# A change to a kernel

A Trainium2 kernel in raw Bass. Each change is traced through the code before it is run; then its result is given, and at the end why.

## The inputs

From the reference program:

~~~python
kernel_name = 'mk_flamingo_gated_d2_seqx_r8_b63ef2'
~~~

The reference program's inputs, by name, type and shape:

~~~text
x: float32 [8, 256, 256]
ctx_2048: float32 [8, 64, 256]
g_xattn: float32 [2]
g_ffn: float32 [2]
L0_xattn_Wq: float32 [256, 256]
L0_xattn_Wg: float32 [256, 256]
L0_xattn_bg: float32 [256]
L0_xattn_Wkv: float32 [512, 256]
L0_xattn_Wo: float32 [256, 256]
L0_ffn_router_w: float32 [8, 256]
L0_ffn_w_gate: float32 [8, 256, 176]
L0_ffn_w_up: float32 [8, 256, 176]
L0_ffn_w_down: float32 [8, 176, 256]
L0_ffn_sw_gate: float32 [256, 704]
L0_ffn_sw_up: float32 [256, 704]
L0_ffn_sw_down: float32 [704, 256]
L0_ffn_shared_gate_w: float32 [256]
L1_xattn_Wq: float32 [256, 256]
L1_xattn_bq: float32 [256]
L1_xattn_Wkv: float32 [256, 512]
L1_xattn_bkv: float32 [512]
L1_xattn_Wp: float32 [256, 256]
L1_xattn_bp: float32 [256]
L1_ffn_router_w: float32 [16, 256]
L1_ffn_gate_w: float32 [16, 176, 256]
L1_ffn_up_w: float32 [16, 176, 256]
L1_ffn_down_w: float32 [16, 256, 176]
L1_ffn_shared_gate_w: float32 [704, 256]
L1_ffn_shared_up_w: float32 [704, 256]
L1_ffn_shared_down_w: float32 [256, 704]
L1_ffn_se_gate_w: float32 [1, 256]
~~~

## The kernel

This version passes the check below. Parts that the changes do not touch are left out, as marked.

~~~python
import math
from contextlib import ExitStack
import concourse.bass as bass
from concourse import mybir
F32 = mybir.dt.float32
F16 = mybir.dt.float16
I16 = mybir.dt.int16
I32 = mybir.dt.int32
U32 = mybir.dt.uint32
ACT = mybir.ActivationFunctionType
ALU = mybir.AluOpType
AX = mybir.AxisListType.X
P = 128
D = 256
# ... lines 15 to 26 left out
def gated_flamingo(nc, a, out):
# ... lines 28 to 50 left out
    with ExitStack() as ctx:
# ... lines 52 to 55 left out
        PS = ctx.enter_context(nc.psum_tensor("PS", [P, 8, 512], F32))
# ... lines 57 to 158 left out
                fn(0, s)
            if rounds > 0:
                with eng.Fori(0, rounds) as i:
                    for s in range(unroll):
                        fn(i * unroll, lead + s)
            for s in range(lead + rounds * unroll, total):
                fn(0, s)
        def at_least(eng, s, base, n):
            if isinstance(base, int) and base + n <= 0:
                return
            assert isinstance(base, int) or n > 0, "a wait on a register's value has to be positive"
            if isinstance(s, Count):
                s, n = s.sem, n + s.start
            if isinstance(base, int):
                if base + n > 0:
                    eng.wait_ge(s, base + n)
            else:
                eng.wait_ge(s, base + n)
        def meet(eng, n):
            eng.drain().then_inc(phase, 1)
            eng.wait_ge(phase, 3 * n)
        brow32 = xnf[0:LO_ROW + 1, 0:3, :]
        brow_hi = xnf[0:LO_ROW + 1, 4:6, :].rearrange("p t d -> p (t d)").bitcast(F16)[:, 0:3 * D].rearrange("p (n d) -> p n d", d=D)
        w0f, w1f, ctxf = reg32[:, 0:2560], reg32[:, 2560:4608], reg32[:, 4608:5632]
        w0v = w0f.rearrange("p (c n) -> p c n", c=C)
        W0_PARTS = (slice(2 * D, 4 * D), slice(0, 2 * D), slice(4 * D, 5 * D))
        w1v = w1f.rearrange("p (c n) -> p c n", c=C)
        rwf = [reg32[:, 5632:5632 + C * 9], reg32[:, 5664:5664 + C * 17]]
        def inside(base, s, lo, hi):
            return not isinstance(base, int) or lo <= base + s < hi
        def bc(ap, n):
            return ap.unsqueeze(len(ap.shape)).broadcast_to(list(ap.shape) + [n])
        kv_ps = sem("kv_ps"); kv_parts = sem("kv_parts"); kv_k = sem("kv_k"); kv_kh = sem("kv_kh")
        kv_kl = sem("kv_kl"); sum_ps = sem("sum_ps"); sum_f = sem("sum_f"); sum_hi = sem("sum_hi")
        nm_ready = sem("nm_ready"); rows_ready = sem("rows_ready")
        a_xn = sem("a_xn"); a_xT = sem("a_xT"); a_xh = sem("a_xh"); a_xl = sem("a_xl"); a_qg = sem("a_qg")
        a_act = sem("a_act"); a_phi = sem("a_phi"); a_phih = sem("a_phih"); a_phil = sem("a_phil")
        a_nd = sem("a_nd"); a_og = sem("a_og"); a_ogT = sem("a_ogT"); a_ogh = sem("a_ogh")
        a_ogl = sem("a_ogl"); a_out = sem("a_out"); a_x = sem("a_x")
        la_e, la_r, la_phi, la_att, la_og = (low32[:, i] for i in range(5))
        la_t = (low32[:, 5], low32[:, 6])
        la_z = sm[:, 0:2, :]
        la_x = [(wkh[:, 2 * u], wkh[:, 2 * u + 1]) for u in range(2)]
        la_ph, la_pl, la_oh, la_ol = (wkh[:, 4 + i] for i in range(4))
        def stats(*tiles):
            nc.vector.drain()
            for n, t in enumerate(tiles):
                nc.vector.bn_stats(bst[:, n, :], x_sb[:, t, :])
            nc.vector.drain()
            for n, t in enumerate(tiles):
                nc.vector.bn_aggr(mv[:, t, :], bst[:, n, :])
        def stats_end(first, end):
            nc.vector.drain()
            nc.vector.tensor_scalar(ve[:, first:end], mv[:, first:end, 1], LN_EPS, None, ALU.add).then_inc(stats_ready, 1)
        EARLY = LATE = 4
        ADD_STEPS = (3, 3, 5, 5, 9, 9, 10, 11, 11, 12, 14, 15, 15, 16, 17, 18)
        PAIRS_LEAD, LAST_PAIRS = 2, NT + 3
        STATS_STEPS = {4: (0, 1), 6: (2, 3), 10: (4, 5), 16: (6, 7), 19: (8, 9, 10, 11)}
        def mm3(out_, lhs, rhs, more=False, begun=False):
            for c in range(C):
                for n, (i, j) in enumerate(HL):
                    last = nc.tensor.matmul(out_, lhs(i, c), rhs(j, c), start=(c == 0 and n == 0 and not begun),
                                            stop=(c == C - 1 and n == 2 and not more))
            return last
        def bias_rows(out_, rows, skip=False):
            return nc.tensor.matmul(out_, ones_h[:, :], rows, start=False, stop=True, skip_group_check=skip)
        KSH = SFULL + 1
        BLK = T // 512
        NSH = BLK * KSH
        HALF = KSH
        HR = 4
        def both(name, *first):
            s = sem(name)
            return Count(s, 0), Count(s, first[0])
        r_xn = both("r_xn", NT // 2)
        r_xT = both("r_xT", NT // 2)
        r_xh = both("r_xh", NT // 2)
        r_xl = both("r_xl", NT // 2)
        r_lg = both("r_lg", NT // 2)
        r_lgc = both("r_lgc", NT // 2)
# ... lines 239 to 245 stand in the diff
            return next(i + 1 for i, end in enumerate(NM_ENDS[l]) if 2 * j < end)
        r_shift = both("r_shift", 1)
        r_exp = both("r_exp", 1)
        r_sel = both("r_sel", 1)
        r_wd = both("r_wd", 1)
        r_count = both("r_count", 1)
        r_past = both("r_past", 1)
        r_texp = both("r_texp", 1)
        r_slots = both("r_slots", 1)
        r_rows = both("r_rows", TOPK[0])
        r_list = both("r_list", 1)
        r_numbers = both("r_numbers", 1)
        r_ids = both("r_ids", 1)
        r_place = both("r_place", 1)
        r_tiles = both("r_tiles", 1)
        stored = both("stored", 16 * (NT // 2))
        wstored = both("wstored", 32)
        s_gu = both("s_gu", NSH)
        s_silu = both("s_silu", NSH)
        s_h = both("s_h", NSH)
        s_hh = both("s_hh", NSH)
        s_hl = both("s_hl", NSH)
        s_d = both("s_d", NSH)
        s_accr = both("s_accr", BLK)
        e_xT = both("e_xT", NG[0])
        e_xh = both("e_xh", NG[0])
        e_xl = both("e_xl", NG[0])
        e_gu = both("e_gu", NG[0])
        e_silu = both("e_silu", NG[0])
        e_h = both("e_h", NG[0])
        e_hT = both("e_hT", NG[0])
        e_hh = both("e_hh", NG[0])
        e_hl = both("e_hl", NG[0])
        e_d = both("e_d", NG[0])
        e_y = both("e_y", NG[0])
        XR = (4, 8)
        CR = 4
        e_ld = list(zip(*(both(f"e_ld{u}", 32 * len(range(u, NG[0], XR[0])) if u < XR[0] else 0) for u in range(XR[1]))))
        e_st = list(zip(*(both(f"e_st{u}", 16 * len(range(u, NG[0], 2))) for u in range(2))))
        c_ld, pair_ld = (list(w) for w in zip(*(both(f"c_ld{r}", 16 * TOPK[0] * NT // CR) for r in range(CR))))
        pair_ld += [Count(sem(f"pair_ld{m}"), 0) for m in range(CR, 2 * CR)]
        PAIR_SEMS = len(pair_ld)
        c_used = both("c_used", NT)
        xnf_flat = xnf[:, :, :].rearrange("p t d -> p (t d)")
        wqp32 = wqp[:, :, :, :].rearrange("p h c n -> p (h c n)").bitcast(F32)
        xg = [[w[:, 2 * PK[l] * u:2 * PK[l] * (u + 1)].rearrange("p (r d) -> p r d", d=PK[l]) for w, places in
               ((xnf_flat, min(XR[l], NT * D // (2 * PK[l]))), (wqp32, 1)) for u in range(places)][:XR[l]] for l in range(2)]
        onehot_r = xnf_flat.bitcast(F16).rearrange("p (k r t) -> p k r t", k=4, t=NT)
        onehot_c = [w0_as_f32.bitcast(F16)[:, 0:TOPK[l] * NT * NS[l]].rearrange("p (k j t) -> p k j t", k=TOPK[l], t=NT)
                    for l in range(2)]
        numbers = [w.rearrange("p (r t) -> p r t", t=NT) for w in
                   (region[:, half - 5120:half - 5120 + P * NT], ctxT[:, :, :, :].rearrange("p h c n -> p (h c n)"))]
        yb = [w0_as_f32[:, 512 * u:512 * (u + 1)] for u in range(2)]
        expert_of = [w0_as_f32[:, 1024:1024 + NS[l] * E[l]].rearrange("p (j e) -> p j e", e=E[l]) for l in range(2)]
        FIRST_ROWS = EXP_COLS // 2 - 7 * 4 * D
        yr = [reg32[:, first:first + 4 * D].rearrange("p (t k d) -> p t k d", k=TOPK[0], d=D)
              for first in (*range(FIRST_ROWS, EXP_COLS // 2, 4 * D), half // 2)]
        GU_PLACES = E[1] * 4 * EG // 2 // D
        first_place = [*range(0, 2 * NT, 2), *range(GU_PLACES, GU_PLACES + 2 * NT - 2, 2), 2 * NT]
        y_pair = [reg32[:, n * D:(n + 2) * D].rearrange("p (t d) -> p t d", d=D) for n in first_place]
        past_ready = sem("past_ready")
        table_zeroed = sem("table_zeroed")
        wv = [sm[:, 12 + u, 0:2] for u in range(2)]
        wtmp = [bst2[:, u, :, :] for u in range(2)]
        def token_rows(ap, t, n, cols):
            r = t * P + (P if t >= NT // 2 else 0)
            return ap[r:r + n * P, cols].rearrange("(n p) d -> p n d", p=P)
        CHOICES = 1
        FRONT_FROM = (0, 1)
        LIST_STEP = tuple(CHOICES + k + 4 for k in TOPK)
        FIRST_STEPS = tuple(max(HALF + 2, n + 1) for n in LIST_STEP)
        def route_turn(pe, l, k):
            j = PAIR_ORDER[l][k]
            at_least(pe, r_xn[l], 0, k + 1)
            at_least(pe, r_xd[l], 0, k + 1)
            at_least(pe, r_xl[l], 0, k - 1)
            for c in range(C):
                for i in range(2):
                    last = nc.tensor.transpose(PS[:, TURN_BANKS[l][k % 2], c * TB + i * P:c * TB + (i + 1) * P],
                                               xnf[:, 2 * j + i, c * P:(c + 1) * P], idf[:, :])
# ... lines 326 to 366 left out
        def route_high(act, l, k):
            j = PAIR_ORDER[l][k]
            at_least(act, r_xT[l], 0, k + 1)
            nc.scalar.activation(xnT[:, 0, :, j * TB:(j + 1) * TB],
                                 PS[:, TURN_BANKS[l][k % 2], :].rearrange("p (c n) -> p c n", c=C), ACT.Copy).then_inc(r_xh[l].sem, 1)
# ... lines 372 to 390 left out
        def route_low(dve, l, k):
            j = PAIR_ORDER[l][k]
            at_least(dve, r_xh[l], 0, k + 1)
            nc.vector.tensor_tensor(xnT[:, 1, :, j * TB:(j + 1) * TB],
                                    PS[:, TURN_BANKS[l][k % 2], :].rearrange("p (c n) -> p c n", c=C),
# ... lines 396 to 825 left out
                nc.vector.scalar_tensor_tensor(wk1[0:r, 2 + u, :], up, 1 / SW, wk1[0:r, u, :],
                                               ALU.mult, ALU.mult).then_inc(s_h[l].sem, 1)
            def shared_low(s):
                u, r = s % 2, (P if s % KSH < SFULL else SREM)
                at_least(dve, s_hh[l], 0, s + 1)
                at_least(dve, s_d[l], 0, s + 1 - HR)
                low = wkh[:, HR + s % HR, :] if r == P else wkh[SREM:2 * SREM, s % HR, :]
                nc.vector.tensor_tensor(low, wk1[0:r, 2 + u, :], wkh[0:r, s % HR, :],
                                        ALU.subtract).then_inc(s_hl[l].sem, 1)
            for s in range(max(HALF + 3, FIRST_STEPS[l])):
                if s == HALF + 2:
                    shared_out(0)
                route_part_dve(dve, l, s)
                if s < HALF:
                    shared_product(s)
                if 1 <= s < HALF + 1:
                    shared_low(s - 1)
            def low_x(base, s):
                at_least(dve, e_xh[l], base, s + 1)
                nc.vector.tensor_tensor(wkh[:, 2 * (s % 2) + 1, :], PS[:, 4 + s % 2, :], wkh[:, 2 * (s % 2), :],
                                        ALU.subtract).then_inc(e_xl[l].sem, 1)
                j = slice(2 * (base + s), 2 * (base + s) + 2) if isinstance(base, int) else bass.ds(base * 2 + 2 * s, 2)
                v = s % 2
                nc.vector.tensor_tensor(wtmp[v][:, :, 0:n_], xg[l][s % XR[l]][:, :, D:D + n_], expert_of[l][:, j, :], ALU.mult)
                dve.drain()
                nc.vector.tensor_reduce(wv[v], wtmp[v][:, :, 0:n_], AX, ALU.add)
                dve.drain()
            def group(base, s):
                u = s % 2
                if inside(base, s, 0, NG[l] - 1):
                    low_x(base, s + 1)
                if inside(base, s, 0, NG[l]):
                    at_least(dve, e_silu[l], base, s + 1)
                    for n in range(2):
                        last = nc.vector.scalar_tensor_tensor(wk1[:, 2 + u, n * EI:(n + 1) * EI], PS[:, 2 * u + n, EI:EG],
                                                              wv[u][:, n:n + 1], wk1[:, u, n * EI:(n + 1) * EI],
                                                              ALU.mult, ALU.mult)
                    last.then_inc(e_h[l].sem, 1)
                if inside(base, s, 1, NG[l] + 1):
                    at_least(dve, e_hh[l], base, s)
                    nc.vector.tensor_tensor(wkh[:, 7 - 2 * u, 0:2 * P], PS[:, 6, 0:2 * P], wkh[:, 6 - 2 * u, 0:2 * P],
                                            ALU.subtract)
                    nc.vector.tensor_tensor(wkh[LOW_AT:LOW_AT + EREM, 6 - 2 * u, 2 * P:4 * P], PS[0:EREM, 6, 2 * P:4 * P],
                                            wkh[0:EREM, 6 - 2 * u, 2 * P:4 * P], ALU.subtract).then_inc(e_hl[l].sem, 1)
                if inside(base, s, 2, NG[l] + 2):
                    at_least(dve, e_d[l], base, s - 1)
                    at_least(dve, e_st[l][u], base * 8, 16 * ((s - 2) // 2))
                    nc.vector.tensor_copy(yb[u], PS[:, 7, :]).then_inc(e_y[l].sem, 1)
            nc.vector.memset(wkh[LOW_AT - 32:LOW_AT, 4::2, 2 * P:4 * P], 0.0)
            dve.drain()
            low_x(0, 0)
            steps(dve, NG[l] + 2, XR[l], XR[l], 3, group)
            for s in range(HALF, NSH + 3):
                i = s - HALF
                if i >= KSH + 2 and (s - 2) % KSH == 0:
                    shared_out((s - 2) // KSH - 1)
                if s < NSH:
                    shared_product(s)
                if l == 0:
                    ahead_dve(dve, i)
                if HALF + 1 <= s < NSH + 1:
                    shared_low(s - 1)
                for n in range(NT):
                    if l == 0 and i == ADD_STEPS[n]:
                        combine(n // 2, n % 2)
                if l == 1 and i <= LAST_PAIRS:
                    combine_pairs(i)
                if l == 0 and i in STATS_STEPS:
                    stats(*STATS_STEPS[i])
                    if EARLY - 1 in STATS_STEPS[i]:
                        stats_end(0, EARLY)
                    if NT - LATE - 1 in STATS_STEPS[i]:
                        stats_end(EARLY, NT - LATE)
        p_v = sem("p_v"); p_vq = sem("p_vq"); p_vT = sem("p_vT"); p_sv = sem("p_sv"); p_wh = sem("p_wh")
        p_k = sem("p_k"); p_kq = sem("p_kq"); p_kT = sem("p_kT"); p_kd = sem("p_kd"); p_kpad = sem("p_kpad"); p_kf = sem("p_kf"); p_ks = sem("p_ks")
        q_xn = sem("q_xn"); q_xT = sem("q_xT"); q_xh = sem("q_xh"); q_xl = sem("q_xl"); q_ps = sem("q_ps")
        q_frac = sem("q_frac"); q_int = sem("q_int"); q_T = sem("q_T"); q_ready = sem("q_ready")
        h_qk = sem("h_qk"); h_max = sem("h_max"); h_exp = sem("h_exp")
        h_pT = [sem(f"h_pT{u}") for u in range(4)]; h_pv = sem("h_pv")
        o_norm = sem("o_norm"); o_T = sem("o_T"); o_hi = sem("o_hi"); o_lo = sem("o_lo"); o_y = sem("o_y"); o_x = sem("o_x")
# ... lines 906 to 912 stand in the diff
                eng.wait_ge(h_pT[n % 4], 16 * (n // 4 + 1))
        GROUPS = NT // 2
        GSTEPS = 2 * PAIRS
        q_row = q_t = xn32[:, 0:2 * D]
        q_hl = xn32[:, 4 * D:6 * D].bitcast(F16).rearrange("p (h n) -> p h n", h=2)
        small = slotv
        q_ic = xn32[:, 8 * D:16 * D].bitcast(F16).rearrange("p (t n) -> p t n", t=2)[:, :, 0:4 * D]
        q_i = q_ic.rearrange("p t (h i d) -> p t h i d", i=4, d=HD)
        o_n = [xn32[:, 2 * D:4 * D], wk1[:, 3, :]]
        q_s = small[:, 2:4, :]
        o_sum = [small[:, 6 + u] for u in range(2)]
        h_nb = [small[:, 10 + u, 0:2] for u in range(3)]
        h_any = [wk1[:, u // 2, u % 2 * (CTX // 2):(u % 2 + 1) * (CTX // 2)].bitcast(F16) for u in range(6)]
        q_iT = [w.bitcast(F16).rearrange("p (g n) -> p g n", n=P) for w in
                (*(xnf[:, 12 + 2 * u:14 + 2 * u, :].rearrange("p t d -> p (t d)") for u in range(2)), xn32[:, 10 * D:12 * D])]
        h_h = [wkh[:, 2 * u:2 * u + 2].rearrange("p a b -> p (a b)") for u in range(4)] + \
            [xnf[:, 2 * u:2 * u + 2, :].rearrange("p t d -> p (t d)").bitcast(F16) for u in range(4)]
        h_p, h_T = h_h[0::2], h_h[1::2]
        h_count = [p_.bitcast(I16) for p_ in h_p]
        k_store = xnf[:, 4:12, :].rearrange("p t d -> p (t d)").bitcast(F16)
        k_rows = [k_store[:, 8 * P * t:8 * P * (t + 1)] for t in range(KT)]
        kf = xnf[:, 12:16, :].rearrange("p t d -> p (t d)")
        def values_pe_products(pe):
            pe.wait_ge(lo_done, 5)
            for m in range(C):
                last = mm3(PS[:, 6 + m, :], lambda i, c: wkv[:, i, c, D + m * P:D + (m + 1) * P],
                           lambda j, c: ctxT[:, j, c, :])
            last.then_inc(p_v, 1)
        v_bank = PS[:, 7, :].bitcast(F16).rearrange("p (m t n) -> p m t n", m=C, t=KT)
        v_rows = [wk1[:, m, 0:CTX // 2].bitcast(F16) for m in range(C)]
        vf = [xnf[:, 8 + 2 * m:10 + 2 * m, :].rearrange("p r d -> p (r d)") for m in range(C)]
        def values_pe_transposes(pe):
            pe.wait_ge(p_vq, 1)
            for m in range(C):
                for t in range(KT):
                    last = nc.tensor.transpose(v_bank[:, m, t], v_rows[m][:, t * P:(t + 1) * P], idh[:, :])
            last.then_inc(p_vT, 1)
        def values_act_weights(act):
            act.wait_ge(p_sv, 1)
            for c in range(C):
                last = nc.scalar.activation(wqp[:, 0, c, D:2 * D], w1v[:, c, 3 * D:4 * D], ACT.Copy,
                                            scale=svw[:, c:c + 1])
            last.then_inc(p_wh, 1)
        def values_act_copies(act):
            act.wait_ge(p_vT, 1)
            for l in range(2):
                act.wait_ge(zeroed[l], 16)
            for m in range(C):
                nc.scalar.activation(Vi[:, :, m * P:(m + 1) * P], v_bank[:, m], ACT.Copy)
        def values_dve_scales(dve):
            dve.wait_ge(p_v, 1)
            for m in range(C):
                nc.vector.tensor_scalar(vf[m], PS[:, 6 + m, :], 1 / SW, bv[:, m:m + 1], ALU.mult, ALU.add)
            dve.drain()
            for m in range(C):
                nc.vector.tensor_reduce(sv[:, m:m + 1], vf[m], AX, ALU.max, apply_absolute_value=True)
            dve.drain()
            nc.vector.tensor_scalar(sv[:, :], sv[:, :], 1 / 127.0, 1e-8, ALU.mult, ALU.max)
            dve.drain()
            nc.vector.tensor_scalar(svw[:, :], sv[:, :], SW * 128.0, None, ALU.mult).then_inc(p_sv, 1)
            nc.vector.reciprocal(sm[:, 7, 0:C], sv[:, :])
        def values_dve_integers(dve):
            dve.drain()
            for m in range(C):
                nc.vector.tensor_scalar(vf[m], vf[m], sm[:, 7, m:m + 1], MAGIC, ALU.mult, ALU.add)
            dve.drain()
            for m in range(C):
                last = nc.vector.tensor_scalar(v_rows[m], vf[m], -MAGIC, None, ALU.add)
            last.then_inc(p_vq, 1)
        def values_dve_weights(dve):
            dve.wait_ge(p_wh, 1)
            for c in range(C):
                nc.vector.scalar_tensor_tensor(wqp[:, 1, c, D:2 * D], w1v[:, c, 3 * D:4 * D], svw[:, c:c + 1],
                                               wqp[:, 0, c, D:2 * D], ALU.mult, ALU.subtract)
        def keys_pe_products(pe, j):
            if j > 0:
                pe.wait_ge(p_kf, j)
            for t in (2 * j, 2 * j + 1):
                bank = PS[:, 7, t % 2 * D:(t % 2 + 1) * D]
                for c in range(C):
                    for n, (i, h) in enumerate(HL):
                        nc.tensor.matmul(bank, ctxT[:, i, c, t * P:(t + 1) * P], wkv[:, h, c, 0:D],
                                         start=(t % 2 == 0 and c == 0 and n == 0), stop=False, skip_group_check=True)
                last = bias_rows(bank, brow[:, BK, :], skip=True)
            last.then_inc(p_k, 1)
        def keys_act_rows(act, j):
            act.wait_ge(p_k, j + 1)
            nc.scalar.activation(kf[:, 2 * j * D:2 * (j + 1) * D], PS[:, 7, :], ACT.Copy).then_inc(p_kf, 1)
        def keys_dve_scales(dve, j):
            s_, r_ = sm[:, 8 + 2 * j:10 + 2 * j, :], sm[:, 4 + 2 * j:6 + 2 * j, :]
            dve.wait_ge(p_kf, j + 1)
            nc.vector.tensor_reduce(s_, kf[:, 2 * j * D:2 * (j + 1) * D].rearrange("p (t h d) -> p t h d", h=HEADS, d=HD),
                                    AX, ALU.max, apply_absolute_value=True)
            dve.drain()
            nc.vector.tensor_scalar(s_, s_, 1.0 / SW / 127.0, 1e-8, ALU.mult, ALU.max)
            dve.drain()
            nc.vector.reciprocal(r_, s_)
            dve.drain()
            nc.vector.tensor_scalar(r_, r_, 1.0 / SW, None, ALU.mult).then_inc(p_ks, 1)
        def keys_pe_transposes(pe, t):
            if t == 0:
                pe.wait_ge(p_kf, 2)
            else:
                pe.wait_ge(p_kd, t)
            pe.wait_ge(p_kq, t // 2 + 1)
            for g in range(PAIRS):
                last = nc.tensor.transpose(PS[:, 7, :].bitcast(F16)[:, g * P:(g + 1) * P],
                                           k_rows[t][:, g * P:(g + 1) * P], idh[:, :])
            last.then_inc(p_kT, 1)
        def keys_act(act, t):
            act.wait_ge(p_kT, t + 1)
            for i in range(2):
                last = nc.scalar.activation(kT[i][:, :, t * P:(t + 1) * P],
                                            PS[:, 7, i * 256:(i + 1) * 256].bitcast(F16)
                                            .rearrange("p (g n) -> p g n", n=P), ACT.Copy, scale=-1.0)
            last.then_inc(p_kd, 1)
        KEY_PARTS, KEYS_AT = 12, 3
        def keys_apart(act, n):
            def clear(w):
                w = w.rearrange("p g (a n) -> p (g a) n", n=P)
                r = w.shape[0]
                return nc.scalar.activation(w, ones_h[0:r, :].unsqueeze(1).broadcast_to([r, w.shape[1], P]), ACT.Copy, scale=0.0)
            if n == 0:
                at_least(act, p_kd, 0, KT)
                for u in range(2):
                    at_least(act, e_st[0][u], 0, 16 * len(range(u, NG[0], 2)))
            g = 2 * (n % 4)
            even = kT[g // 4][:, g % 4:g % 4 + 2, :]
            if n < 4:
                last = nc.scalar.activation(kT_odd[P // 2:P, g:g + 2, :], even[P // 2:P], ACT.Copy)
            elif n < 8:
                last = clear(kT_odd[0:P // 2, g:g + 2, :])
            else:
                last = clear(even[P // 2:P])
            if n == KEY_PARTS - 1:
                last.then_inc(p_kpad, 1)
        def deviations_dve(dve, n, first, end):
# ... lines 1050 to 1057 stand in the diff
            at_least(pe, q_ready, 0, 2 * G)
            for n in range(4):
                last = nc.tensor.transpose(q_bank[:, n * P:(n + 1) * P], q_row[:, n * P:(n + 1) * P], idf[:, :])
            last.then_inc(q_xT, 1)
        def query_products(pe, G, j):
            at_least(pe, q_xl, 0, G + 1)
            out_ = q_bank[:, j * D:(j + 1) * D]
            mm3(out_, lambda i, c: q_hl[:, i, (2 * j + c) * P:(2 * j + c + 1) * P],
                lambda i, c: wqp[:, i, c, 0:D], more=True)
            last = bias_rows(out_, brow[:, BQ, :])
            if j == 1:
# ... lines 1069 to 1074 stand in the diff
                last = nc.tensor.transpose(q_bank.bitcast(F16)[:, g * P:(g + 1) * P],
                                           q_ic[:, t % 2, g * P:(g + 1) * P], idh[:, :])
            last.then_inc(q_T, 1)
        def queries_act(act, G):
            at_least(act, q_xT, 0, G + 1)
            at_least(act, q_ps, 0, G)
            nc.scalar.activation(q_hl[:, 0, :], q_bank, ACT.Copy).then_inc(q_xh, 1)
        def query_copies(act, t):
            at_least(act, q_T, 0, t + 1)
            at_least(act, h_qk, 0, 2 * (t - 2) * PAIRS)
            nc.scalar.activation(q_iT[t % 3].rearrange("p g n -> p (g n)"), q_bank.bitcast(F16),
                                 ACT.Copy).then_inc(q_ready, 1)
        def queries_low(dve, G):
            at_least(dve, q_xh, 0, G + 1)
            at_least(dve, q_ps, 0, G)
            nc.vector.tensor_tensor(q_hl[:, 1, :], q_bank, q_hl[:, 0, :], ALU.subtract).then_inc(q_xl, 1)
        q4 = q_bank.rearrange(heads2, h=HEADS, d=HD)
        def query_largest(dve, G):
            at_least(dve, q_ps, 0, G + 1)
            at_least(dve, q_int, 0, 2 * G)
            nc.vector.tensor_reduce(q_s, q4, AX, ALU.max, apply_absolute_value=True)
        def query_scales(dve, G):
            dve.drain()
            nc.vector.tensor_scalar(q_s, q_s, 0.25 / SW / 127.0, 1e-8, ALU.mult, ALU.max)
            dve.drain()
            nc.vector.reciprocal(small[:, 0:2, :], q_s)
        def query_fractions(dve, G):
            dve.drain()
            nc.vector.tensor_tensor(q_t.rearrange(heads2, h=HEADS, d=HD), q4, bc(small[:, 0:2, :], HD),
                                    ALU.mult).then_inc(q_frac, 1)
        def ahead_pe(pe, i):
            if i == 9:
                at_least(pe, e_y[0], 0, NG[0])
                queries_pe(pe, 0)
            if i == 11:
                for j in range(2):
                    query_products(pe, 0, j)
            if i == 14:
                query_transposes(pe, 0)
        def ahead_act(act, i):
            if i == 9:
                queries_act(act, 0)
            if i == 14:
                query_copies(act, 0)
            if KEYS_AT <= i < KEYS_AT + KEY_PARTS:
                keys_apart(act, i - KEYS_AT)
        def ahead_dve(dve, i):
            if i == 8:
                deviations_dve(dve, 3, 0, EARLY)
            if i == 7:
                nc.vector.memset(q_i[:, :, :, 3, :], 0.0)
            if i == 10:
                queries_low(dve, 0)
            if i == 12:
# ... lines 1129 to 1142 stand in the diff
                if pair == 0:
                    at_least(pe, q_ready, 0, t + 1)
                for h in range(2):
                    at_least(pe, h_exp, 0, 2 * s + h + 1 - LB)
                    keys = kT_odd[:, pair, :] if h else kT[pair // 4][:, pair % 4, :]
                    nc.tensor.matmul(PS[:, (2 * s + h) % LB, :], q_iT[t % 3][:, pair, :], keys, start=True, stop=True).then_inc(h_qk, 1)
            def weighted(s):
# ... lines 1150 to 1158 stand in the diff
                        last = nc.tensor.matmul(w_bank[t % 2][:, head * HD:(head + 1) * HD],
                                                h_T[s % 4][:, (h * KT + k) * P:(h * KT + k + 1) * P],
                                                Vi[:, k, head * HD:(head + 1) * HD], start=(k == 0), stop=(k == KT - 1))
# ... lines 1162 to 1168 stand in the diff
            def project(o, j):
                at_least(pe, o_lo, 0, o + 1)
                out_ = o_bank[:, j * D:(j + 1) * D]
                mm3(out_, lambda i, c: o_hl[:, i, (2 * j + c) * P:(2 * j + c + 1) * P],
                    lambda i, c: wqp[:, i, c, D:2 * D], more=True)
                last = bias_rows(out_, brow[:, BP, :])
                if j == 1:
                    last.then_inc(o_y, 1)
            at_least(pe, s_h[0], 0, NSH)
            pe.wait_ge(p_kpad, 1)
            for s in range(AHEAD):
                logits(s)
            at_least(pe, s_accr[0], 0, BLK)
# ... lines 1182 to 1189 stand in the diff
                if G is not None:
                    queries_pe(pe, G)
                for j in range(2):
                    G = query_step(s, PRODUCTS + j)
                    if G is not None:
                        query_products(pe, G, j)
                    G = query_step(s, BACK + 2 * j)
                    if G is not None:
                        query_transposes(pe, 2 * G + j)
                o = output_step(s, 5)
                if o is not None:
                    output_transposes(o)
                for j in range(2):
                    o = output_step(s, 8 + j)
                    if o is not None:
                        project(o, j)
            for k in range(BEHIND):
                weighted(NQ - BEHIND + k)
                if k < 3:
                    route_turn(pe, 1, k)
                if 1 <= k:
                    route_logits(pe, 1, k - 1)
            last_ = GROUPS - 1
            output_transposes(last_)
            route_turn(pe, 1, 3)
            route_turn(pe, 1, 4)
            project(last_, 0)
            project(last_, 1)
            route_logits(pe, 1, 3)
            route_turn(pe, 1, 5)
            route_logits(pe, 1, 4)
            route_turn(pe, 1, 6)
            pe.wait_ge(shared_ready[1], 1)
            shared_gate_up(pe, 1, 0)
            route_turn(pe, 1, 7)
            for k in range(5, NT // 2):
                route_logits(pe, 1, k)
        def attn1_act(act):
            def exponentials(s):
                u, pair, v = s % 3, s % PAIRS, (s // PAIRS) % 2
                wait_transposed(act, s - 4)
                if s == 2:
                    at_least(act, c_used[0], 0, NT)
                for h in range(2):
                    head = 2 * pair + h
                    at_least(act, h_max, 0, 2 * s + h + 1)
                    nc.scalar.activation(h_count[s % 4][:, h * CTX:(h + 1) * CTX], PS[:, (2 * s + h) % LB, :], ACT.Exp, scale=-1.0, bias=h_nb[u][:, h:h + 1],
                                         accum_out=o_sum[v][:, head:head + 1]).then_inc(h_exp, 1)
            def output_high(o):
                at_least(act, o_T, 0, o + 1)
                at_least(act, o_y, 0, o)
                nc.scalar.activation(o_hl[:, 0, :], o_bank, ACT.Copy, scale=FRAC).then_inc(o_hi, 1)
            at_least(act, s_hl[0], 0, NSH)
            at_least(act, s_d[0], 0, NSH)
            for s in range(NQ):
                t, pair = s // PAIRS, s % PAIRS
                exponentials(s)
                if s == 1:
                    query_copies(act, 1)
                G = query_step(s, HIGH_Q)
                if G is not None:
                    queries_act(act, G)
                for j in range(2):
                    G = query_step(s, COPIES + 2 * j)
                    if G is not None:
                        query_copies(act, 2 * G + j)
                o = output_step(s, 6)
                if o is not None:
                    output_high(o)
            route_even(act, 1, 0)
            route_even(act, 1, 1)
            route_high(act, 1, 0)
            route_even(act, 1, 2)
            route_high(act, 1, 1)
            at_least(act, h_pv, 0, NQ)
            route_even(act, 1, 3)
            route_high(act, 1, 2)
            route_even(act, 1, 4)
            output_high(GROUPS - 1)
            route_high(act, 1, 3)
# ... lines 1270 to 1276 left out
        def attn1_dve(dve):
            def maxima(s):
                at_least(dve, h_exp, 0, 2 * (s - 3) + 2)
                for h in range(2):
                    at_least(dve, h_qk, 0, 2 * s + h + 1)
                    nc.vector.tensor_scalar(h_any[(2 * s + h) % 6], PS[:, (2 * s + h) % LB, :], LEVELS, None, ALU.add, ALU.min,
                                            accum_out=h_nb[s % 3][:, h:h + 1]).then_inc(h_max, 1)
            def normalised(t):
                at_least(dve, h_pv, 0, (t + 1) * PAIRS)
# ... lines 1286 to 1288 left out
                nc.vector.tensor_tensor(o_n[t // 2 % 2][:, t % 2 * D:(t % 2 + 1) * D].rearrange("p (h d) -> p h d", d=HD),
                                        w_bank[t % 2].rearrange("p (h d) -> p h d", d=HD), bc(small[:, 4], HD),
                                        ALU.mult).then_inc(o_norm, 1)
            def output_low(o):
                at_least(dve, o_hi, 0, o + 1)
                at_least(dve, o_y, 0, o)
                nc.vector.scalar_tensor_tensor(o_hl[:, 1, :], o_bank, FRAC, o_hl[:, 0, :],
                                               ALU.mult, ALU.subtract).then_inc(o_lo, 1)
            def update(o):
                at_least(dve, o_y, 0, o + 1)
                xt = x_sb[:, 2 * o:2 * o + 2, :].rearrange("p t d -> p (t d)")
                nc.vector.scalar_tensor_tensor(xt, o_bank, tgw[:, 1:2], xt, ALU.mult, ALU.add).then_inc(o_x, 1)
            for s in range(NQ):
                t, pair = s // PAIRS, s % PAIRS
# ... lines 1303 to 1312 left out
                if pair == BEHIND + 1 and 1 <= t <= NT:
                    normalised(t - 1)
                G = query_step(s, LOW_Q)
                if G is not None:
                    queries_low(dve, G)
                G = query_step(s, LARGEST)
                if G is not None:
                    query_largest(dve, G)
                G = query_step(s, SCALES)
                if G is not None:
                    query_scales(dve, G)
                G = query_step(s, FRACTIONS)
# ... lines 1325 to 1353 left out
            output_low(GROUPS - 1)
# ... lines 1355 to 1360 left out
            update(GROUPS - 1)
# ... lines 1362 to 1424 left out
        def split_turn(s):
            free = [r for r in range(NQ) if all(query_step(r, j) is None for j in (ROWS, *range(PARTS, PARTS + 4)))]
# ... lines 1427 to 1569 left out
        def query_integers(pl, t):
# ... lines 1571 to 1573 left out
            at_least(pl, q_frac, 0, t // 2 + 1)
# ... lines 1575 to 1604 left out
        def attn1_pool(pl, inverse_deviation):
            for s in range(NQ):
# ... lines 1607 to 1615 left out
                G = query_step(s, ROWS)
# ... lines 1617 to 1622 left out
                for j in range(2):
                    G = query_step(s, PARTS + 2 * j)
                    if G is not None:
                        query_integers(pl, 2 * G + j)
                    G = query_step(s, PARTS + 1 + 2 * j)
# ... lines 1628 to 2045 left out
~~~

## The check

Each version is built for the chip and then run in the instruction-level simulator with its race detector on. The run must end, and the outputs must be finite and agree with the reference within bounds. A version can fail by a data race, a semaphore race, a deadlock, NaN or inf, wrong values, a read of memory that it has not written, or a refusal by the build. The simulator fills memory that was never written with NaN and refuses most reads of bytes that still belong to an earlier tile.

## Change 1, to the kernel above

~~~diff
--- before.py
+++ after.py
@@ -239,7 +239,7 @@
         r_xd = both("r_xd", NT // 2)
         r_nm = both("r_nm", 1)
         PAIR_ORDER = (tuple(range(NT // 2)), (4, 5, 6, 0, 1, 2, 3, 7))
-        TURN_BANKS = ((0, 1), (4, 7))
+        TURN_BANKS = ((0, 1), (4, 5))
         NM_ENDS = ((NT,), (NT - 4, NT - 2, NT))
         NM_STEP = HEADS * (NT // 2 - 1) - 1
         def scale_of(l, j):
@@ -906,7 +906,7 @@
         PAIRS = HEADS // 2
         NQ = NT * PAIRS
         LATE_STEPS = (20, 36)
-        AHEAD, BEHIND, LB = 2, 4, 5
+        AHEAD, BEHIND, LB = 2, 4, 6
         STEPS = NQ + 2 * PAIRS
         def wait_transposed(eng, n):
             if n >= 0:
@@ -1050,8 +1050,8 @@
             dve.wait_ge(rstd_ready, n)
             nc.vector.scalar_tensor_tensor(nmr[:, first:end], mv[:, first:end, 0], -1.0, rstd[:, first:end],
                                            ALU.mult, ALU.mult).then_inc(nm_ready, 1)
-        o_bank, q_bank = PS[:, 5, :], PS[:, 7, :]
-        w_bank = PS[:, 6, 0:D], PS[:, 5, 0:D]
+        o_bank = q_bank = PS[:, 7, :]
+        w_bank = PS[:, 6, 0:D], PS[:, 6, D:2 * D]
         heads2 = "p (t h d) -> p t h d"
         def queries_pe(pe, G):
             at_least(pe, q_xn, 0, G + 1)
@@ -1069,6 +1069,7 @@
                 last.then_inc(q_ps, 1)
         def query_transposes(pe, t):
             at_least(pe, q_int, 0, t + 1)
+            at_least(pe, o_x, 0, t // 2 - 1)
             if t % 2:
                 at_least(pe, q_ready, 0, t)
             for g in range(PAIRS):
@@ -1129,14 +1130,18 @@
                 query_largest(dve, 0)
                 query_scales(dve, 0)
                 query_fractions(dve, 0)
-        ROWS, TO_PE, HIGH_Q, LOW_Q, PRODUCTS, LARGEST, SCALES, FRACTIONS, PARTS, BACK, COPIES = 0, 0, 2, 4, 4, 7, 8, 9, 11, 12, 13
+        ROWS, TO_PE, HIGH_Q, LOW_Q, PRODUCTS, LARGEST, SCALES, FRACTIONS, PARTS, BACK, COPIES = 0, 0, 1, 3, 3, 6, 6, 7, 9, 12, 13
         def chain_start(G):
-            return max((GSTEPS - 1) * (G - 1), GSTEPS * (G - 1) - 3)
+            return max((GSTEPS - 1) * (G - 1), GSTEPS * (G - 1) - 2)
         def query_step(s, job):
             return next((G for G in range(1, GROUPS) if chain_start(G) + job == s), None)
         def output_step(s, j):
             o = s // GSTEPS - 1
             return o if s % GSTEPS == j and o >= 0 else None
+        def weighted_at(w):
+            if w > 0 and w % PAIRS == 0:
+                return ()
+            return (w - 1, w) if w > 1 and w % PAIRS == 1 else (w,) if w >= 0 else ()
         def attn1_pe(pe):
             def logits(s):
                 t, pair = s // PAIRS, s % PAIRS
@@ -1150,9 +1155,7 @@
                 t, pair = s // PAIRS, s % PAIRS
                 wait_transposed(pe, s)
                 if pair == 0:
-                    at_least(pe, o_norm, 0, t - 1)
-                    if t % 2:
-                        at_least(pe, o_x, 0, t // 2)
+                    at_least(pe, o_norm, 0, t)
                 for h in range(2):
                     head = 2 * pair + h
                     for k in range(KT):
@@ -1162,7 +1165,7 @@
                 last.then_inc(h_pv, 1)
             def output_transposes(o):
                 at_least(pe, o_norm, 0, 2 * o + 2)
-                at_least(pe, o_x, 0, o)
+                at_least(pe, q_frac, 0, min(o + 3, GROUPS))
                 for n in range(4):
                     last = nc.tensor.transpose(o_bank[:, n * P:(n + 1) * P], o_n[o % 2][:, n * P:(n + 1) * P], idf[:, :])
                 last.then_inc(o_T, 1)
@@ -1182,8 +1185,8 @@
             for s in range(NQ):
                 if s + AHEAD < NQ:
                     logits(s + AHEAD)
-                if s >= BEHIND:
-                    weighted(s - BEHIND)
+                for w in weighted_at(s - BEHIND):
+                    weighted(w)
                 if s == 0:
                     query_transposes(pe, 1)
                 G = query_step(s, TO_PE)
~~~

### Trace

1. The diff, in order.
 - `TURN_BANKS` for layer 1 goes from (4, 7) to (4, 5).
 - `LB` 5 to 6: logits rotate over PSUM banks 0-5.
 - `o_bank` and `q_bank` are both bank 7; the `w_bank` halves both lie in bank 6.
 - `query_transposes` gains a wait on `o_x`.
 - Query job offsets move; `chain_start` uses -2 instead of -3.
 - `weighted_at` is new: it defers the first weighted step of each tile after the first by one step.
 - `weighted` waits on `o_norm >= t`; its `o_x` wait goes.
 - `output_transposes` trades `o_x >= o` for `q_frac >= min(o+3, GROUPS)`.
 - The PE loop calls `weighted` through `weighted_at`.

2. Sizes: `q_bank.bitcast(F16)` holds 1024 columns in `PAIRS` blocks of 128, so PAIRS = 8. `xnf` use gives NT = 16, hence NQ = 128, GROUPS = 8, GSTEPS = 16.

3. Logits rotation. Index n = 2s+h reuses the bank of n-6. The wait is `h_exp >= 2s+h+1-LB` = n-5, exactly the exponential of n-6. For s=3, h=0: n=6, bank 0, `h_exp >= 1`. For s=127: n=254, bank 2, needs 249. The exponential itself waits `h_max`, so the DVE read is finished too. Bank 5 is first written by `logits(2)` in step 0, after `s_accr >= BLK`, `s_h >= NSH` and the earlier `e_y >= NG` wait. The printed expert users of banks 4 and 5 are finished by then. The rotation closes.

4. `weighted_at` coverage. w=0 gives (0,), w=1 gives (1,), w=8 gives (), w=9 gives (8, 9), w=120 gives (), w=121 gives (120, 121). Negative w gives (). The loop ends at w=123 and the tail issues 124-127. Every step occurs once and in order.

5. Does DVE read bank 6 while PE writes its other half? `normalised(t-1)` waits `h_pv >= 8t`, so PE has finished all of tile t-1. The next writer, `weighted(8t)`, waits `o_norm >= t`, which is the completion of that read. No other weighted matmul stands between. `start` on k=0 clears has-written bits across the bank on the written quadrants, as the Trainium skill's PSUM page states, but not data; each head's group ends before the next starts. Both collision and lost sums close.

6. Does that wait deadlock? Step 21: PE issues `logits(23)`, then `weighted(16)` waits `o_norm >= 2`. DVE supplies it at its step 21, pair 5, from `h_pv >= 16`, and `weighted(15)` was issued at PE step 19. Logits through 23 are already out. ACT's `wait_transposed(s-4)` for exponential 20 concerns 16, whose transposition does not need `weighted(16)`. No cycle.

7. Query starts: G=1 0, G=2 max(15,14)=15, G=3 30, G=4 max(45,46)=46, G=7 94. Jobs: `queries_pe` +0, high +1, low +3, products +3/+4, largest and scales +6, fractions +7, parts +9..+12, back +12/+14, copies +13/+15. `query_largest` precedes `query_scales`, which begins with a drain, so `q_s` is not read early. For G=1, ACT step 1 runs `query_copies(act, 1)` before `queries_act`, releasing PE's `q_ready >= 2`; the order holds.

8. Bank 7, from query to output. For o=0 PE reaches the transposes at step 21 and needs `q_frac >= 3`, G=2, done at DVE step 22. Printed logits are ahead to 23, so DVE can get there if its maxima run no more than one step ahead. For o=1: step 37, `q_frac >= 4`, G=3 at 37. For o=2: step 53, G=4 at 53. Each output thus starts after the last DVE read of the open query products. ACT's earlier copies were ordered by `queries_pe` waiting `q_ready >= 2G`.

9. Bank 7, from output to query. `query_transposes(t)` waits `o_x >= t//2-1`: t=2 gives 0 and returns, t=4 gives 1 (update 0), t=6 gives 2, t=14 gives 6. PE steps: G=2 at 27 against projects at 24, 25; G=4 at 58 against 56, 57. Later `queries_pe` follows through `q_ready`. The DVE step of `update` is left out; PE has logits out to two steps past the wait, and the projection ends at offset 9.

10. Output without a following query. For o=6 (step 117) nothing names `q_ready >= 16`. But `logits(119)` in that same step waits `h_exp >= 234`, and ACT's copy of t=15 is at its step 109; the skill states ACT is strict FIFO. For o=7 the removed `o_x >= 7` matters: `update(6)` reads bank 7. `output_transposes(7)` waits `o_norm >= 16`, incremented by `normalised(15)` after all 128 weighted steps, later in DVE's FIFO than update 6 if that stands in the loop, as `update(GROUPS - 1)` alone after it suggests. `update(5)` is covered by t=14's wait. This closes on DVE order.

11. Transposed keys and queries in time: `logits(32)` at PE step 30 needs `q_ready >= 5`, copied at ACT step 28; `logits(112)` at step 110 needs t=14, copied at 107. `queries_pe(3)` at step 30 needs t=5, copied at ACT step 30, whose `q_T` was issued at 29 and whose `exponentials(30)` uses logits issued at 28. Progress holds.

12. The tail. The last exponentials: s=127 in banks 2, 3; s=125 in banks 4, 5. In the earlier rotation bank 4 held index 254, the very last head pair, so the same entry waits `r_xn`, `r_xd` had to follow a later ACT read than bank 4 and 5 need now. Turn k=1 in bank 5 follows k=0 on PE. The former reader of bank 5, the output, is now in bank 7, and the `w_bank` half of the odd tiles, which was in bank 5 too, is now in bank 6. `route_turn` still waits `r_xl >= k-1` for reuse.

13. Does `route_logits` in the tail touch bank 6, now busy with tile 15, or bank 7? Its lines are left out, as are the banks of `shared_gate_up`. Bank 5 was already barred to unguarded use there by the old output, but bank 6 was freer before. No printed line shows a clash.

14. Forecast. The riskiest new access is the output transpose into the shared bank 7; it is closed by `at_least(pe, q_frac, 0, min(o + 3, GROUPS))` one way and `at_least(pe, o_x, 0, t // 2 - 1)` the other. What remains open is only in omitted lines: a tail use of bank 6, or a late DVE update. The printed code points to a pass.

Verdict before the run: it passes the check (chance of passing: 72 in 100).

### Result

The version passed the check.

## Why change 1 passed

A near version failed with a data race:

~~~text
PsumBankConflict: PSUM bank conflict (core 0): Activation READ(PS) and the earlier PE WRITE(PS) both use PSUM bank 7, partitions 0-31, and nothing orders them: the earlier instruction is PE instruction #3792 and engine Activation is only synchronized with PE instructions through #3788.
Prior Instruction I-12509 :  PE Matmult out=[dt.float32@PS_set+3968:[[4096, 128], [1, 128]]] in=[dt.float32@sb_idf_set:[[128, 128], [1, 128]], dt.float32@sb_xnf_set+384:[[4096, 128], [1, 128]]] start_tensor_calc=True stop_tensor_calc=True is_transpose=True tile_size=(128, 128) tile_position=(0, 0)  update:S[r_xT]++1
[cut]
~~~

From that version to this one:

~~~diff
--- before.py
+++ after.py
@@ -240,5 +240,5 @@
         r_nm = both("r_nm", 1)
         PAIR_ORDER = (tuple(range(NT // 2)), (4, 5, 6, 0, 1, 2, 3, 7))
-        TURN_BANKS = ((0, 1), (4, 7))
+        TURN_BANKS = ((0, 1), (4, 5))
         NM_ENDS = ((NT,), (NT - 4, NT - 2, NT))
         NM_STEP = HEADS * (NT // 2 - 1) - 1
~~~

The easiest place to break is the tail, where the turns of layer 1 are interleaved with the last output group.

PE issues `output_transposes(last_)` and then `route_turn(pe, 1, 3)`, with no wait for `output_high(GROUPS - 1)` between them. After `o_bank = q_bank = PS[:, 7, :]`, that ACT copy reads bank 7. With `TURN_BANKS` at (4, 5), the odd turn k=3 writes bank 5, so the two never meet.

The near version kept (4, 7). Its message names a PE transpose at PS+3968, which is bank 7, column 384, from xnf+384. That is the last transpose of the turn with j=0, and `PAIR_ORDER[1][3]` is 0, so k=3. ACT was synchronized through #3788, four instructions before #3792. A turn has four transposes, so #3788 is likely the last output transpose, and the unnamed reader is likely `output_high(GROUPS - 1)`.

The rule comes from the message, and the PSUM page agrees: engines sharing a bank and quadrant need an order.

Bank 5 also carries logits under `LB` = 6, last at index 251. `route_turn` for k=1 follows `weighted(125)`, whose `wait_transposed` needs that step's probabilities. Bank 4 last holds index 250. Its guard before turn 0 is likely `r_xn` or `r_xd`, whose increments are left out.

The trace in hindsight. Step 12 decided it with "The former reader of bank 5, the output, is now in bank 7", but it never named what (4, 7) would hit: turn 3 against the last output copy. Its claim about `r_xn` and `r_xd` after the last ACT read rests on left-out increments. Step 10 guessed that update 6 precedes `normalised(15)` on DVE, and step 13 left the banks of `route_logits` and `shared_gate_up` open. The pass shows no conflict from these in the simulator; the chip is not run.

To carry over. When a long-lived buffer moves to another PSUM bank, list every other user of the new bank through the tail, including the next layer's first writes, and find the wait between each write and the earlier buffer's last reader.
